# A change to a kernel

A Trainium2 kernel in raw Bass. Each change is traced through the code before it is run; then its result is given, and at the end why.

## The inputs

From the reference program:

~~~python
kernel_name = 'mk_adaln_ffn_d4_seqx_r8_fb1cd3'
~~~

The reference program's inputs, by name, type and shape:

~~~text
x: float32 [4, 256, 256]
fside_BxSxS_0: float32 [4, 256, 256]
cond_512: float32 [4, 64]
L0_cond_w: float32 [256]
L0_cond_u: float32 [256]
L0_ffn_w_gate: float32 [1024, 256]
L0_ffn_w_up: float32 [1024, 256]
L0_ffn_w_down: float32 [256, 1024]
L1_cond_w: float32 [256]
L1_cond_u: float32 [256]
L1_ffn_rw1: float32 [256, 128]
L1_ffn_rw2: float32 [128, 8]
L1_ffn_w1: float32 [8, 256, 1024]
L1_ffn_b1: float32 [8, 1024]
L1_ffn_w2: float32 [8, 1024, 256]
L1_ffn_b2: float32 [8, 256]
L2_cond_w: float32 [256]
L2_cond_u: float32 [256]
L2_ffn_wq_gate: int32 [704, 256]
L2_ffn_s_gate: float32 [704]
L2_ffn_wq_up: int32 [704, 256]
L2_ffn_s_up: float32 [704]
L2_ffn_wq_down: int32 [256, 704]
L2_ffn_s_down: float32 [256]
L3_cond_w: float32 [256]
L3_cond_u: float32 [256]
L3_ffn_ln_w: float32 [256]
L3_ffn_ln_b: float32 [256]
L3_ffn_W1: float32 [1024, 256]
L3_ffn_b1: float32 [1024]
L3_ffn_W2: float32 [256, 1024]
L3_ffn_b2: float32 [256]
~~~

## The kernel

This version passes the check below. Parts that the changes do not touch are left out, as marked.

~~~python
from contextlib import ExitStack
import concourse.bass as bass
from concourse import mybir
P = 128
ALU = mybir.AluOpType
ACT = mybir.ActivationFunctionType
F32 = mybir.dt.float32
BF16 = mybir.dt.bfloat16
I32 = mybir.dt.int32
I16 = mybir.dt.int16
U32 = mybir.dt.uint32
AX = mybir.AxisListType
MAGIC = 1.5 * 2.0 ** 23
def bass_adaln_ffn_stack(nc: bass.Bass, A, out: bass.AP):
    B, S, C = A["x_bsc"].shape[0], 256, 256
    NT = B * S
    T = NT // P
    KC = C // P
    L = 4
    H0 = 1024
    HC0 = H0 // P
    E = A["moe_w1"].shape[0]
    HI = A["moe_w1"].shape[2]
    IC = HI // P
    HC2 = A["q_gateT"].shape[1] // P
# ... lines 26 to 29 left out
    RING = 3
    TILES = (2 * NT + E) // P + E
    with ExitStack() as ctx:
        def sb(name, shape, dt=F32):
            return ctx.enter_context(nc.sbuf_tensor(name, shape, dt))
# ... lines 35 to 38 left out
        ek = sb("ek", [P, KC, NT])
        ekv = sb("ekv", [P, KC, NT])
        g = sb("g", [P, 2, KC, NT])
        y1 = sb("y1", [P, T, C])
        scr = sb("scr", [P, 7360])
        nf, nb, df, db, gv = (scr[:, i * NT:(i + 1) * NT] for i in range(5))
        decay = scr[:, 5 * NT:6 * NT + 1]
        template = scr[:, 6 * NT + 8:7 * NT + 9]
        ratio = sb("ratio", [P, 2, KC, NT])
        yT = sb("yT", [P, KC, NT])
        big = sb("big", [P, 16384])
        small = sb("small", [P, 1200])
        wu = sb("wu", [P, 2, L, KC])
        ew = sb("ew", [P, L, KC])
        cond = sb("cond", [P, B, A["cond"].shape[1]])
        tf = sb("tf", [P, 4, B])
        identf = sb("identf", [P, P])
        identb = sb("identb", [P, P], BF16)
        pick = sb("pick", [P, P], BF16)
        onesf = sb("onesf", [P, P])
        magic = sb("magic", [P, 2])
        w3T = sb("w3T", [P, 2, KC * H3], BF16)
        ps = [ctx.enter_context(nc.psum_tensor(f"bank{i}", [P, 512], F32)) for i in range(8)]
        wgu = big[:, 0:4096].rearrange("p (m k h) -> p m k h", m=2, k=KC)
        wd = big[:, 4096:6144].rearrange("p (c n) -> p c n", c=HC0)
        wgu_t = big[:, 6144:8192].bitcast(BF16).rearrange("p (m k h) -> p m k h", m=2, k=KC)
        wd_t = big[:, 8192:9216].bitcast(BF16).rearrange("p (c n) -> p c n", c=HC0)
        z = big[:, 9216:13312].rearrange("p (t h) -> p t h", t=4)
# ... lines 67 to 73 stand in the diff
        r0 = [big[:, 13312:14336], big[:, 14336:15360], yT[:, 0], yT[:, 0]]
        swept = [(df, db, nf, nb), (yT[:, 0], yT[:, 1], big[:, 11264:12288], big[:, 12288:13312])]
        swept += [swept[0], swept[0]]
        gv0 = [gv, big[:, 15360:16384], gv, gv]
        decay0 = [decay, big[:, 9216:9216 + NT + 1], decay, decay]
        silu0 = big[:, 15360:16384].rearrange("p (b n) -> p b n", b=2)
        W2_AT = KC * HI
        EW = W2_AT + IC * C
        hT = [yT[:, k].rearrange("p (c t) -> p c t", c=IC) for k in range(2)]
        W1_AT = RING * EW + NT
        b1r = big[0:E, W1_AT:W1_AT + HI]
        b1s = big[:, W1_AT + W2_AT:W1_AT + W2_AT + IC * TILES].rearrange("p (c j) -> p c j", c=IC)
        w1c = [w3T[:].rearrange("p m n -> p (m n)").bitcast(F32), big[:, W1_AT:W1_AT + W2_AT], y1[:].rearrange("p t c -> p (t c)")]
        gcT = big[0:2 * E, RING * EW:RING * EW + NT]
        yr = [y1[:], g[:, 0].rearrange("p k (a c) -> p (k a) c", c=C)]
        qgu = scr[:, 0:3072].rearrange("p (m k h) -> p m k h", m=2, k=KC)
        qd = scr[:, 3072:4608].rearrange("p (c n) -> p c n", c=HC2)
        sdrow = scr[:, 4608:4864]
# ... lines 92 to 112 left out
        w3nat = [ek[:].rearrange("p k t -> p (k t)"), ekv[:].rearrange("p k t -> p (k t)")]
        w3q = v[:].rearrange("p k t -> p (k t)").bitcast(BF16).rearrange("p (m n) -> p m n", m=2)
# ... lines 115 to 127 left out
        xg = sb("xg", [P, 3, C])
        ygT = sb("ygT", [P, 2, KC, P])
        nident = ygT[:, 0, 0]
        yo = sb("yo", [P, 2, C])
        squares0 = [xg[:, j // 2].bitcast(BF16)[:, (j % 2) * C:(j % 2 + 1) * C] for j in range(6)] + \
# ... lines 133 to 139 stand in the diff
        cand = small[:, 256:320].rearrange("p (t e) -> p t e", t=T)
        mask = small[:, 320:448].rearrange("p (t k e) -> p t k e", t=T, k=2)
        nmask = small[:, 448:576].rearrange("p (t k e) -> p t k e", t=T, k=2)
        top = small[:, 576:592].rearrange("p (k t) -> p k t", k=2)
        idx = small[:, 592:608].rearrange("p (k t) -> p k t", k=2)
        act_e = small[:, 608:624].rearrange("p (k e) -> p k e", k=2)
        iota_e = small[:, 624:632]
        iota99 = small[:, 632:640]
        rmax = small[:, 640:648]
        rsum = small[:, 648:656]
        gc = small[:, 656:784].rearrange("p (t m e) -> p t m e", t=T, m=2)
        tmp64 = small[:, 784:848].rearrange("p (t e) -> p t e", t=T)
        rt = sb("rt", [P, 6, T * E])
# ... lines 153 to 159 stand in the diff
        tbase = small[:, 88:96]
        iota_t = sb("iota_t", [P, TILES])
        tcmp = sb("tcmp", [P, TILES, E])
        ex3 = small[:, 864:1120].rearrange("p (k n) -> p k n", k=4)
        ex_w = [ex3, tcmp[:].rearrange("p t e -> p (t e)").rearrange("p (k n) -> p k n", k=3)]
        te_ = sb("te_", [P, 3, TILES])
        table = sb("table", [P, 2 * TILES + E], I32)
        crow = sb("crow", [P, E])
        crow_f = sb("crow_f", [P, 1])
        crow_i = sb("crow_i", [P, 1], U32)
        sgu = small[:, 848:860].rearrange("p (m c) -> p m c", m=2)
        st3 = small[:, 1120:1168].rearrange("p (t s) -> p t s", t=T)
# ... lines 172 to 187 stand in the diff
        ld_yr = [sem(f"ld_yr_{i}") for i in range(T)]
        block = ctx.enter_context(nc.Block())
        turns = ["x0"]
        for p in range(G):
            turns += [(p, c) for c in range(HC2)]
# ... lines 193 to 213 left out
        def transpose_w3(pe, te):
            pe.wait_ge(s["w3q"], 2)
            for b in range(4):
                bank = ps[b][:].bitcast(BF16)
                for j in range(8):
                    if b < 2:
                        src = w3q[:, 0, j * C + b * P:j * C + (b + 1) * P]
                    else:
                        c, k = 4 * (b - 2) + j // 2, j % 2
                        src = w3q[:, 1, k * H3:(k + 1) * H3].rearrange("p (i r) -> p r i", r=HC3)[:, c]
# ... lines 224 to 226 left out
        def _(sp):
# ... lines 228 to 230 left out
            sp.dma_start(v[:, 0], kT[:, 0]).then_inc(s["ld_v"], 16)
            sp.dma_start(v[:, 1], kT[:, 1]).then_inc(s["ld_v1"], 16)
            for m, n in enumerate(("gateT", "upT")):
                sp.dma_start(wgu[:, m], A[n].rearrange("(k p) h -> p k h", p=P)).then_inc(s["ld_wgu"], 16)
            sp.dma_start(wd, A["downT"].rearrange("(c p) n -> p c n", p=P)).then_inc(s["ld_wd"], 16)
            sp.dma_start(x[:], A["x_bsc"].rearrange("b (s p) c -> p (b s) c", p=P)).then_inc(s["ld_x"], 16)
            sp.dma_start(rw1[:], A["rw1"].rearrange("(k p) n -> p k n", p=P)).then_inc(s["ld_router"], 16)
            sp.dma_start(rw2[:], A["rw2"]).then_inc(s["ld_router"], 16)
# ... lines 239 to 246 stand in the diff
                if e == RING:
                    sp.wait_ge(s["table_ready"], 1)
                if e >= RING:
                    last = sp.value_load(table[0:1, 2 * TILES + e - RING:2 * TILES + e - RING + 1], min_val=1, max_val=TILES)
                    sp.wait_ge(s["ps2_ready"], last)
                at = (e % RING) * EW
                sp.dma_start(big[:, at:at + W2_AT].rearrange("p (k i) -> p k i", k=KC),
                             A["moe_w1"][e].rearrange("(k p) i -> p k i", p=P)).then_inc(s["ld_w"], 16)
# ... lines 255 to 263 left out
        def _(pool):
            gp = nc.gpsimd
            steps = [0]
            def link(ins):
                steps[0] += 1
                ins.then_inc(s["pool_step"], 1)
                pool.wait_ge(s["pool_step"], steps[0])
# ... lines 271 to 276 left out
            gp.memset(magic[:, 0:1], MAGIC)
            gp.memset(magic[:, 1:2], -MAGIC)
            gp.memset(pexp, -0.5)
            for w in (decay0[0], decay0[1], template):
                gp.memset(w[:, 0:NT + 1:S], 0.0)
# ... lines 282 to 288 stand in the diff
                             pattern=[[1, P]], channel_multiplier=-1)
            gp.memset(reset.rearrange("p (e t) -> p e t", t=T)[:, :, 0:1], 0.0).then_inc(s["iota_done"], 1)
            link(gp.affine_select(out=identf[:], in_=identf[:], compare_op=ALU.not_equal, fill=1.0, base=0,
                                  pattern=[[-1, P]], channel_multiplier=1))
# ... lines 293 to 317 stand in the diff
            pool.wait_ge(s["ld_l3rows"], 16 * 5)
            link(gp.tensor_copy(br, brf))
            link(gp.tensor_tensor(brf[64:P], brf[64:P], br[64:P], ALU.subtract))
            link(gp.tensor_copy(br[64:P], brf[64:P]))
# ... lines 322 to 336 stand in the diff
            for i in range(T):
                for k in range(2):
                    gp.indirect_dma_start(out=yr[k][:, i], out_offset=None, in_=YG,
                                          in_offset=bass.IndirectOffsetOnAxis(ap=posi[:, k, i:i + 1], axis=0))\
                      .then_inc(ld_yr[i], 16)
# ... lines 342 to 344 left out
        def _(act):
            sc = nc.scalar
            steps = [0]
            def link(ins):
                steps[0] += 1
                ins.then_inc(s["act_step"], 1)
                act.wait_ge(s["act_step"], steps[0])
# ... lines 352 to 373 left out
            def ternary(m):
                src = wgu[:, m] if m < 2 else wd
# ... lines 376 to 381 left out
            for b in range(B):
                ins = sc.activation(decay[:, b * S + 1:(b + 1) * S], tf[:, 2, b:b + 1].to_broadcast([P, S - 1]), ACT.Copy,
                                    scale=ew[:, 0, 0:1])
# ... lines 385 to 394 left out
            for m in range(3):
                src = wgu[:, m] if m < 2 else wd
# ... lines 397 to 421 left out
            for i in range(T):
                sc.activation(y0t[:, i], y0t[:, i], ACT.Identity, bias=magic[:, 0:1],
                              scale=kq[:, i:i + 1]).then_inc(s["q_magic"], 1)
            decay_of(3)
            def silu(i):
                for h in range(2):
# ... lines 428 to 431 left out
                    sc.activation(silu0[:, n % 2], ps[6 - 2 * (n % 2)][:], ACT.Silu,
                                  scale=fx[:, 0, i:i + 1]).then_inc(s["silu_ready"], 1)
# ... lines 434 to 438 left out
            def offset(i):
                act.wait_ge(s["scale2"], i // 2 + 1)
                sc.activation(z[:, i % 4], z[:, i % 4], ACT.Identity, bias=magic[:, 0:1],
                              scale=kq[:, i:i + 1]).then_inc(s["q2_magic"], 1)
# ... lines 443 to 474 left out
            for h in range(2):
                for k in range(KC):
                    act.wait_ge(s["y1_tr"], 2 * h + k + 1)
                    sc.activation(yT[:, k, h * 512:(h + 1) * 512], ps[4 + 2 * h + k][:], ACT.Copy).then_inc(s["yT_ready"], 1)
            for h in range(2):
                act.wait_ge(s["rh_ready"], h + 1)
                sc.activation(hrT[:, h * 512:(h + 1) * 512], ps[h][:], ACT.Gelu).then_inc(s["rh_gelu"], 1)
            act.wait_ge(s["lg_shift"], 1)
# ... lines 483 to 502 stand in the diff
                    act.wait_ge(s["ps1_ready"], 2 * (j - 1))
                sc.activation(ygT[:, j % 2].rearrange("p k t -> p (k t)"), ps[0][:, 0:C], ACT.Copy).then_inc(s["xt_copy"], 1)
            def gelu_tile(j):
                if j >= 2:
                    act.wait_ge(s["ps2_ready"], j - 1)
                for c in range(IC):
# ... lines 509 to 512 left out
                    if c % 4 == 3:
                        ins.then_inc(s["h1_ready"], 1)
            def store_yo(j):
                act.wait_ge(s["ps2_ready"], j + 1)
                if j >= 2:
                    act.wait_ge(yg_stored[j % 2], 16 * (j // 2))
# ... lines 519 to 530 stand in the diff
                              A["w3b"].rearrange("(c p) k -> p c k", p=P)).then_inc(s["ld_w3"], 16)
            def load_l2():
                for m, n in enumerate(("q_gateT", "q_upT")):
                    act.dma_start(qgu[:, m].bitcast(I32), A[n].rearrange("(k p) h -> p k h", p=P)).then_inc(s["ld_l2"], 16)
                act.dma_start(qd.bitcast(I32), A["q_downT"].rearrange("(c p) n -> p c n", p=P)).then_inc(s["ld_l2"], 16)
            def load_rows():
                act.wait_ge(s["ratio_ready"], 4)
                for dst, n in ((sdrow, "s_down"), (lnw, "ln_w"), (lnb, "ln_b"), (brf[:, 0:H3], "b3a"), (brf[:, H3:H3 + C], "b3b")):
                    act.dma_start(dst, A[n].unsqueeze(0).to_broadcast([P, A[n].shape[0]])).then_inc(s["ld_l3rows"], 16)
# ... lines 540 to 556 stand in the diff
                sc.activation(w3T[:, 1, (b - 2) * 1024:(b - 1) * 1024], ps[b][:].bitcast(BF16), ACT.Copy).then_inc(s["w3_copy2"], 1)
            for b in range(2, 4):
                act.wait_ge(s["r3_tr"], b + 1)
                sc.activation(r3t[:, 2 * b:2 * b + 2].rearrange("p t c -> p (t c)"), ps[4 + b][:], ACT.Copy).then_inc(s["r3_copy2"], 1)
            def sigmoid_l2(p):
                act.wait_ge(s["xt2_tr"], p + 1)
# ... lines 563 to 569 left out
            def silu_l2(p, c):
# ... lines 571 to 574 left out
                sc.activation(silu2[n % 3], bank_of((p, c))[:, 0:256], ACT.Silu,
                              scale=sgu[:, 0, c:c + 1]).then_inc(s["silu2_ready"], 1)
# ... lines 577 to 633 left out
        def _(dve):
            ve = nc.vector
            steps = [0]
            def link(ins):
                steps[0] += 1
                ins.then_inc(s["dve_step"], 1)
                dve.wait_ge(s["dve_step"], steps[0])
# ... lines 641 to 658 left out
            def sweep(n, of_den, back=None):
# ... lines 660 to 669 left out
                src = (ek if of_den else ekv)[:, k]
                fwd, bwd = swept[n][0:2] if of_den else swept[n][2:4]
                if not back:
                    ve.tensor_tensor_scan(fwd, decay0[n][:, 0:NT], src, 0.0, ALU.mult, ALU.add).then_inc(s["swept"], 1)
# ... lines 674 to 683 left out
                ve.tensor_tensor(gv0[n], g[:, n // KC, n % KC], v[:, n % KC], ALU.mult).then_inc(s["gv0_ready"], 1)
# ... lines 685 to 695 left out
            def y0_of(n):
# ... lines 697 to 701 left out
                ins.then_inc(s["num_used"], 1)
                dve.wait_ge(s["num_used"], n + 1)
                dve.wait_ge(s["sx_ready"], B)
                yk = y0t[:, :, n * P:(n + 1) * P]
                ve.tensor_tensor(yk, yk, d.rearrange("p (t c) -> p t c", t=T), ALU.mult).then_inc(s["y0_ready"], 1)
            def rt1_of(n, b, src):
# ... lines 708 to 772 stand in the diff
            sweep(0, False)
            sweep(1, True)
            make_ekv(1)
            dve.wait_ge(s["wabs_sum"], 1)
            link(ve.tensor_scalar(wmean, ps[7][:, 0:3], 1.0 / (C * H0), 1e-5, ALU.mult, ALU.max))
            ve.reciprocal(wscale, wmean).then_inc(s["wscale_ready"], 1)
# ... lines 779 to 790 left out
            for h in range(2):
                ve.tensor_reduce(amax[:, 4 * h:4 * h + 4], y0t[:, 4 * h:4 * h + 4], AX.X, ALU.max,
                                 apply_absolute_value=True).then_inc(s["stat_max"], 1)
# ... lines 794 to 823 left out
            def amax_z(i):
                dve.wait_ge(s["z_ready"], 2 * i + 2)
                ve.tensor_reduce(amax[:, i:i + 1], z[:, i % 4], AX.X, ALU.max,
                                 apply_absolute_value=True).then_inc(s["amax2"], 1)
            def floor_n3(h):
                dve.wait_ge(s["den_ps"], 4 + h)
                ve.tensor_scalar(dc[1][:, h * 512:(h + 1) * 512], ps[3][:], 1e-8, None, ALU.max).then_inc(s["n3_taken"], 1)
# ... lines 831 to 891 left out
                ve.tensor_tensor(yb, yb, rt1[:, 2 * b:2 * b + 2], ALU.mult).then_inc(s["y1_ready"], 1)
# ... lines 893 to 899 left out
            ve.tensor_tensor(lg, l_ps, rmax.unsqueeze(2).to_broadcast([P, T, E]), ALU.subtract).then_inc(s["lg_shift"], 1)
# ... lines 901 to 914 left out
            ve.tensor_tensor(msum.rearrange("p (e t) -> p t e", t=T), mask[:, :, 0], mask[:, :, 1], ALU.add).then_inc(s["masks_ready"], 1)
# ... lines 916 to 924 left out
            link(ve.tensor_tensor(tbase, tend, nti, ALU.subtract))
            link(ve.tensor_scalar(tbase, tbase, float(P), None, ALU.mult))
            link(ve.scalar_tensor_tensor(slot, offs, 1.0, tbase.unsqueeze(2).to_broadcast([P, E, T]), ALU.add, ALU.add))
            for k in range(2):
# ... lines 929 to 934 stand in the diff
            link(ve.tensor_scalar(te_[:, 0], te_[:, 0], float(E - 1), None, ALU.min))
            link(ve.tensor_scalar(te_[:, 1], te_[:, 0], float(RING), -float(RING), ALU.is_ge, ALU.mult))
            link(ve.tensor_scalar(te_[:, 2], te_[:, 0], 2.0 * RING, -float(RING), ALU.is_ge, ALU.mult))
            link(ve.tensor_tensor(te_[:, 1], te_[:, 1], te_[:, 2], ALU.add))
# ... lines 939 to 946 stand in the diff
            gate, coef = gc[:, :, 1], gc[:, :, 0]
            ve.tensor_tensor(gate, mask[:, :, 0], top[:, 0].unsqueeze(2).to_broadcast([P, T, E]), ALU.mult)
            link(ve.tensor_tensor(tmp64, mask[:, :, 1], top[:, 1].unsqueeze(2).to_broadcast([P, T, E]), ALU.mult))
            link(ve.tensor_tensor(gate, gate, tmp64, ALU.add))
            link(ve.tensor_reduce(act_e, ps[3][:, 128:128 + 2 * T * E].rearrange("p (t k e) -> p k e t", t=T, k=2), AX.X, ALU.add))
            link(ve.tensor_scalar(act_e, act_e, 1.0, None, ALU.min))
            for k in range(2):
                link(ve.tensor_tensor(nmask[:, :, k], nmask[:, :, k], act_e[:, k].unsqueeze(1).to_broadcast([P, T, E]), ALU.mult))
                link(ve.tensor_tensor(nmask[:, :, k], nmask[:, :, k], top[:, k].unsqueeze(2).to_broadcast([P, T, E]), ALU.mult))
            link(ve.tensor_tensor(coef, nmask[:, :, 0], nmask[:, :, 1], ALU.add))
            ve.tensor_tensor(gate, gate, coef, ALU.add).then_inc(s["gate_ready"], 1)
            def block_scales(n=64, ex3=ex3):
                link(ve.tensor_scalar(ex3[:, 0, 0:n].bitcast(I32), ex3[:, 0, 0:n].bitcast(I32), 0x7F800000, None, ALU.bitwise_and))
# ... lines 960 to 1005 stand in the diff
            for b in range(2):
                dve.wait_ge(s["r3_tr"], b + 1)
                ve.tensor_copy(r3t[:, 2 * b:2 * b + 2].rearrange("p t c -> p (t c)"), ps[4 + b][:]).then_inc(s["r3_copy"], 1)
            dve.wait_ge(s["br_ready"], 1)
            ve.tensor_copy(b1t.rearrange("p (r i) -> p r i", r=HC3),
                           br[:, 0:H3].rearrange("p (i r) -> p r i", r=HC3)).then_inc(s["b1_ready"], 1)
# ... lines 1012 to 1015 left out
                ve.tensor_tensor(pair(x, p), pair(x, p), ps[bias_banks[p]][:], ALU.add).then_inc(s["bias_added"], 1)
# ... lines 1017 to 1020 left out
                    ve.scalar_tensor_tensor(x[:, i], yr[1][:, i], top[:, 1, i:i + 1], x[:, i], ALU.mult, ALU.add).then_inc(s["l1_done"], 1)
# ... lines 1022 to 1024 left out
                ve.tensor_tensor(yT[:, :, c], yT[:, :, c], ratio[:, 0, :, c], ALU.mult).then_inc(s["y2T_ready"], 1)
# ... lines 1026 to 1035 left out
                ve.tensor_tensor(pair(x, p), pair(x, p), ps[3][:], ALU.add).then_inc(s["x_l2"], 1)
# ... lines 1037 to 1040 left out
                ve.tensor_tensor(pair(res, p), y3[p % 2], pair(r3t, p), ALU.mult).then_inc(s["y3_ready"], 1)
# ... lines 1042 to 1048 left out
                ve.tensor_scalar(ss[:, 2 * p:2 * p + 2], mv3[:, 2 * p:2 * p + 2, 1], 1e-5, None, ALU.add).then_inc(s["var3"], 1)
# ... lines 1050 to 1098 left out
                ve.tensor_tensor(x[:, i], x[:, i], ob2, ALU.add).then_inc(s["x_done"], 1)
# ... lines 1100 to 1147 left out
        def _(pe):
# ... lines 1149 to 1274 left out
            for h in range(2):
# ... lines 1276 to 1278 left out
                ins.then_inc(s["rh_ready"], 1)
            for i in range(T):
                pe.wait_ge(s["rh_gelu"], i // 4 + 1)
                ins = te.matmul(ps[2][:, i * E:(i + 1) * E], hrT[:, tile_cols(i)], rw2[:], start=True, stop=True)
            ins.then_inc(s["logits"], 1)
            pe.wait_ge(s["masks_ready"], 1)
# ... lines 1285 to 1297 stand in the diff
                    pe.wait_ge(s["xt_copy"], j)
                for k in range(KC):
                    ins = te.transpose(ps[0][:, k * P:(k + 1) * P], xg[:, j % 3, k * P:(k + 1) * P], identf[:])
                ins.then_inc(s["xt_ready"], 1)
            def down_tile(j, at):
                pe.wait_ge(s["h1_ready"], 2 * j + 2)
                if j >= 2:
                    pe.wait_ge(s["yo_ready"], j - 1)
                for c in range(IC):
                    ins = te.matmul(ps[5 + 2 * (j % 2)][:, 0:C], hT[j % 2][:, c], big[:, bass.ds(at + (W2_AT + c * C), C)],
                                    start=(c == 0), stop=(c == IC - 1))
                ins.then_inc(s["ps2_ready"], 1)
# ... lines 1310 to 1316 stand in the diff
            for j in range(TILES):
                at = pe.value_load(table[0:1, j:j + 1], min_val=0, max_val=(RING - 1) * EW)
                pe.wait_ge(s["w1_ready"], j + 1)
                pe.wait_ge(s["xt_copy"], j + 1)
                if j >= 2:
                    pe.wait_ge(s["h1_ready"], 2 * (j - 1))
                for c in range(IC):
                    for k in range(KC):
                        ins = te.matmul(ps[1 + 2 * (j % 2) + c // 4][:, (c % 4) * P:(c % 4 + 1) * P],
                                        w1c[j % 3][:, k * HI + c * P:k * HI + (c + 1) * P], ygT[:, j % 2, k], start=(k == 0), stop=(k == KC - 1))
                    if c % 4 == 3:
                        ins.then_inc(s["ps1_ready"], 1)
                if j + 1 < TILES:
# ... lines 1330 to 1335 stand in the diff
            pe.wait_ge(s["ratio_ready"], 4)
            pe.wait_ge(s["yo_ready"], TILES)
            ratio_to_tokens(3, 4, s["r3_tr"])
            pe.wait_ge(s["w3_copy"], 2)
            pe.wait_ge(s["w3_copy2"], 2)
            pe.wait_ge(s["r3_copy"], 2)
# ... lines 1342 to 1347 stand in the diff
                    ins.then_inc(s["bias_ready"], 1)
            def x_to_channels(p):
                pe.wait_ge(s["l1_done"], 2 * p + 2)
                if freed(f"x{p}"):
                    of, count = freed(f"x{p}")
# ... lines 1353 to 1448 left out
def kernel(**inputs):
# ... lines 1450 to 1453 left out
    B, S, C = a["x"].shape
# ... lines 1455 to 1488 left out
    A = {n[3:]: nc.dram_tensor(n, w.shape, mybir.dt.from_np(w.dtype), kind="ExternalInput").ap()
# ... lines 1490 to 1494 left out
~~~

## The check

Each version is built for the chip and then run in the instruction-level simulator with its race detector on. The run must end, and the outputs must be finite and agree with the reference within bounds. A version can fail by a data race, a semaphore race, a deadlock, NaN or inf, wrong values, a read of memory that it has not written, or a refusal by the build. The simulator fills memory that was never written with NaN and refuses most reads of bytes that still belong to an earlier tile.

## Change 1, to the kernel above

~~~diff
--- before.py
+++ after.py
@@ -67,7 +67,6 @@
         q0T = big[:, 13312:14336].bitcast(BF16).rearrange("p (k t) -> p k t", k=KC)
         q2T = [big[:, w:w + 512].bitcast(BF16).rearrange("p (c t) -> p c t", c=HC0) for w in (14336, 14848)]
         squares = yT[:, 1, 0:512].bitcast(BF16)
-        den = [df, nf]
         y0t = ratio[:, 0].rearrange("p k t -> p (k t)").rearrange("p (t c) -> p t c", t=T)
         rt1 = ratio[:, 1].rearrange("p k t -> p (k t)").rearrange("p (t c) -> p t c", t=T)
         dc = [w3T[:, k].bitcast(F32) for k in range(2)]
@@ -133,7 +132,7 @@
                    [yo[:, 0].bitcast(BF16)[:, j * C:(j + 1) * C] for j in range(2)]
         zeros = sb("zeros", [P, C])
         tri = sb("tri", [P, P])
-        XG = nc.dram_tensor("slot_rows", (TILES * P, C), F32, kind="Internal").ap()
+        Y1 = nc.dram_tensor("token_rows", (1 + NT, C), F32, kind="Internal").ap()
         YG = nc.dram_tensor("slot_outputs", (TILES * P, C), F32, kind="Internal").ap()
         lg = small[:, 128:192].rearrange("p (t e) -> p t e", t=T)
         pr = small[:, 192:256].rearrange("p (t e) -> p t e", t=T)
@@ -153,7 +152,15 @@
         msum, incl, offs, slot, reset, ctiles = (rt[:, i] for i in range(6))
         posf = small[:, 96:112].rearrange("p (k t) -> p k t", k=2)
         posi = sb("posi", [P, 2, T], U32)
-        iota_p = sb("iota_p", [P, 1])
+        iota_p = sb("iota_p", [P, 2])
+        iota_r = sb("iota_r", [P, P], BF16)
+        iota_i = sb("iota_i", [P, 2, T], BF16)
+        slot_of = sb("slot_of", [P, 3, 2 * T])
+        in_slot = yT[:, 0].bitcast(BF16).rearrange("p (n q) -> p n q", n=2 * T)
+        in_tile = yT[:, 1, 0:T * TILES].bitcast(BF16).rearrange("p (n j) -> p n j", n=2 * T)
+        holds = yT[:, 1, 256:256 + T * 2 * TILES].bitcast(BF16).rearrange("p (n m j) -> p n m j", n=2 * T, m=2)
+        rowf = sb("rowf", [P, 2, TILES])
+        rowi = sb("rowi", [P, TILES], U32)
         of_tile = sb("of_tile", [P, TILES])
         nti = small[:, 72:80]
         tend = small[:, 80:88]
@@ -172,16 +179,15 @@
         mv3 = small[:, 1168:1184].rearrange("p (t s) -> p t s", t=T)
         pexp = small[:, 1184:1192]
         hrT = db
-        NAMES = """zeroed zero_fill ld_sgu ld_v ld_small ld_w ld_w3 ld_cb y1_ready y1_tr cum_ready pos_ready
-            table_ready crow_ready scattered xt_ready xt_copy h1_ready ld_b2
+        NAMES = """zeroed ld_sgu ld_v ld_small ld_w ld_w3 ld_cb y1_ready y1_tr cum_ready pos_ready
+            table_ready crow_ready xt_ready xt_copy h1_ready ld_b2
             yo_ready ld_v1 ld_wgu ld_wd ld_x ld_router ld_l2 ld_l3rows consts iota_done
             act_step dve_step pool_step tf_sum tf_ready tf2_ready decay_ready sx_ready ek_raw ek_ready ekv_ready clamped euk_ready
-            den_ready den_sum num_sum scanned inv_ready gv_ready gv_used ratio_ready gv0_ready swept den_ps num_ps dc_ready n3_taken r0_ready num_used wabs wabs_sum wscale_ready w_ternary y0_ready
+            ratio_ready gv0_ready swept den_ps num_ps dc_ready n3_taken r0_ready num_used wabs wabs_sum wscale_ready w_ternary y0_ready
             stat_sq stat_max stat_tok pow_ready scale_ready q_magic q_tr qT_ready gu_ready
             silu_ready z_ready sq2 amax2 rms2_in rms2_pow scale2 q2_magic q2_tr q2T_ready
-            down_ready x_l0 sig1 yT_ready rh_ready rh_gelu logits lg_shift lg_exp masks_ready             gate_ready gcT_tr gcT_ready ps1_ready ps2_ready bias_ready l1_done w3exp
-            w3q w3t w3_copy l2_int xt2_tr sig2 y2T_ready gu2_ready silu2_ready h2_ready down2 x_l2             r3_tr r3_copy sig3 y3_ready var3 pow3 hq3 hq3_tr hq3T u3_ready a3_ready g3_ready q3_ready
-            q3_tr q3T_ready d3_ready ob_ready x_done stored w3_copy2 r3_copy2 bias_added br_ready b1_ready ld_b1 b1_turned b1s_ready w1_ready""".split()
+            down_ready x_l0 sig1 yT_ready rh_ready rh_gelu logits lg_shift lg_exp masks_ready             gate_ready gcT_tr gcT_ready ps1_ready ps2_ready bias_ready l1_done             w3q w3t w3_copy l2_int xt2_tr sig2 y2T_ready gu2_ready silu2_ready h2_ready down2 x_l2             r3_tr r3_copy sig3 y3_ready var3 pow3 hq3 hq3_tr hq3T u3_ready a3_ready g3_ready q3_ready
+            q3_tr q3T_ready d3_ready ob_ready x_done stored w3_copy2 r3_copy2 bias_added br_ready b1_ready ld_b1 b1_turned b1s_ready w1_ready y1_stored a_ready b_ready rows_ps rows_ready ek_free zero_row""".split()
         s = {n: sem(n) for n in NAMES}
         ld_xg = [sem(f"ld_xg_{i}") for i in range(3)]
         yg_stored = [sem(f"yg_stored_{i}") for i in range(2)]
@@ -239,8 +245,7 @@
             sp.dma_start(cb[E:2 * E, :], A["moe_b2"]).then_inc(s["ld_b2"], 16)
             sp.dma_start(sgu, A["s_gu"]).then_inc(s["ld_sgu"], 16)
             sp.wait_ge(s["zeroed"], 1)
-            sp.dma_start(XG.rearrange("(n p) c -> p n c", p=P),
-                         zeros[:].unsqueeze(1).to_broadcast([P, TILES, C])).then_inc(s["zero_fill"], 16)
+            sp.dma_start(Y1[0:1, :], zeros[0:1, :]).then_inc(s["zero_row"], 16)
             sp.wait_ge(s["x_l0"], T)
             sp.dma_start(b1r, A["moe_b1"]).then_inc(s["ld_b1"], 16)
             for e in range(E):
@@ -282,7 +287,13 @@
             link(gp.iota(cand[:, 0, :].bitcast(I32), pattern=[[1, E]], base=0, channel_multiplier=0))
             gp.tensor_copy(iota_e, cand[:, 0, :].bitcast(I32))
             link(gp.iota(crow_i[:].bitcast(I32), pattern=[[0, 1]], base=0, channel_multiplier=1))
-            gp.tensor_copy(iota_p[:], crow_i[:].bitcast(I32))
+            gp.tensor_copy(iota_p[:, 0:1], crow_i[:].bitcast(I32))
+            link(gp.iota(rowi[:, 0:1].bitcast(I32), pattern=[[0, 1]], base=1, channel_multiplier=1))
+            gp.tensor_copy(iota_p[:, 1:2], rowi[:, 0:1].bitcast(I32))
+            link(gp.iota(xg[:, 0, 0:P].bitcast(I32), pattern=[[1, P]], base=0, channel_multiplier=0))
+            gp.tensor_copy(iota_r[:], xg[:, 0, 0:P].bitcast(I32))
+            link(gp.iota(xg[:, 1, 0:2 * T].bitcast(I32), pattern=[[0, 2], [1, T]], base=0, channel_multiplier=0))
+            gp.tensor_copy(iota_i[:], xg[:, 1, 0:2 * T].bitcast(I32).rearrange("p (k t) -> p k t", k=2))
             link(gp.iota(table[:, 0:TILES], pattern=[[1, TILES]], base=0, channel_multiplier=0))
             gp.tensor_copy(iota_t[:], table[:, 0:TILES])
             gp.affine_select(out=tri[:], in_=tri[:], compare_op=ALU.is_gt, fill=0.0, base=0,
@@ -293,25 +304,24 @@
             gp.affine_select(out=nident, in_=nident, compare_op=ALU.not_equal, fill=-1.0, base=0,
                              pattern=[[-1, P]], channel_multiplier=1)
             gp.tensor_copy(identb[:], identf[:]).then_inc(s["consts"], 1)
-            def make_g(n):
-                l, k = (n // KC) % 2, n % KC
-                pool.wait_ge(s["euk_ready"], n + 1)
-                link(gp.tensor_tensor(g[:, l, k], g[:, l, k], ek[:, k], ALU.subtract))
-                gp.tensor_tensor(gv, g[:, l, k], v[:, k], ALU.mult).then_inc(s["gv_ready"], 1)
             def power(i, src_sem, n, dst, src, dst_sem):
                 pool.wait_ge(src_sem, n)
                 gp.tensor_tensor(dst, src, pexp[:, 0:dst.shape[1]], ALU.pow).then_inc(dst_sem, 1)
             power(0, s["stat_tok"], 1, r_, ss, s["pow_ready"])
             for q in range(T // 2):
                 power(q, s["rms2_in"], q + 1, r_[:, 2 * q:2 * q + 2], ss[:, 2 * q:2 * q + 2], s["rms2_pow"])
-            make_g(4)
-            pool.wait_ge(s["pos_ready"], 1)
-            pool.wait_ge(s["y1_ready"], T // 2)
-            pool.wait_ge(s["zero_fill"], 16)
-            for i in range(T):
-                for k in range(2):
-                    gp.indirect_dma_start(out=XG, out_offset=bass.IndirectOffsetOnAxis(ap=posi[:, k, i:i + 1], axis=0),
-                                          in_=y1[:, i], in_offset=None).then_inc(s["scattered"], 16)
+            for b in range(T // 2):
+                pool.wait_ge(s["y1_ready"], b + 1)
+                gp.dma_start(Y1[1 + 2 * b * P:1 + (2 * b + 2) * P, :].rearrange("(t p) c -> p t c", p=P),
+                             y1[:, 2 * b:2 * b + 2]).then_inc(s["y1_stored"], 16)
+            pool.wait_ge(s["y1_stored"], 16 * (T // 2))
+            pool.wait_ge(s["zero_row"], 16)
+            pool.wait_ge(s["rows_ready"], 1)
+            for j in range(TILES):
+                if j >= 3:
+                    pool.wait_ge(s["xt_ready"], j - 2)
+                gp.indirect_dma_start(out=xg[:, j % 3], out_offset=None, in_=Y1,
+                                      in_offset=bass.IndirectOffsetOnAxis(ap=rowi[:, j:j + 1], axis=0)).then_inc(ld_xg[j % 3], 16)
             link(gp.memset(pick[:], 0.0))
             for row in (0, 64, 96):
                 link(gp.memset(pick[row:row + 1, :], 1.0))
@@ -322,15 +332,10 @@
             link(gp.tensor_tensor(brf[96:P], brf[96:P], br[96:P], ALU.subtract))
             gp.tensor_copy(br[96:P], brf[96:P]).then_inc(s["br_ready"], 1)
             pool.wait_ge(s["br_ready"], 1)
-            for m in range(2):
-                pool.wait_ge(s["w3exp"], m + 1)
-                w3v = w3nat[m].rearrange("p (n j) -> p n j", j=32)
-                half = ex_w[m][:, 1].unsqueeze(2).to_broadcast([P, 64, 32])
-                link(gp.tensor_tensor(w3v, w3v, half, ALU.add))
-                gp.tensor_tensor(w3q[:, m].rearrange("p (n j) -> p n j", j=32), w3v, half, ALU.subtract).then_inc(s["w3q"], 1)
             for b in range(2):
                 pool.wait_ge(yg_stored[b], 16 * (TILES // 2))
             pool.wait_ge(s["crow_ready"], 1)
+            pool.wait_ge(s["pos_ready"], 1)
             pool.wait_ge(s["ratio_ready"], 4)
             gp.indirect_dma_start(out=cb[0:E, :], out_offset=None, in_=YG,
                                   in_offset=bass.IndirectOffsetOnAxis(ap=crow_i[0:E, :], axis=0)).then_inc(s["ld_cb"], 16)
@@ -483,20 +488,24 @@
             sc.activation(pr, lg, ACT.Exp).then_inc(s["lg_exp"], 1)
             for n in range(4, 2 * L):
                 euk(n)
-            for h in range(2):
+            def copy_gcT(h):
                 act.wait_ge(s["gcT_tr"], h + 1)
-                sc.activation(gcT[:, h * 512:(h + 1) * 512], ps[4 + h][0:2 * E, :], ACT.Copy).then_inc(s["gcT_ready"], 1)
-            act.wait_ge(s["den_ready"], 1)
-            link(sc.activation(ratio[:, 1, 0], den[0], ACT.Ln))
-            sc.activation(ratio[:, 1, 0], ratio[:, 1, 0], ACT.Exp, scale=-1.0).then_inc(s["inv_ready"], 1)
+                sc.activation(gcT[:, h * 512:(h + 1) * 512], ps[6][0:2 * E, :], ACT.Copy).then_inc(s["gcT_ready"], 1)
+            def copy_w1(j):
+                at = act.value_load(table[0:1, j:j + 1], min_val=0, max_val=(RING - 1) * EW)
+                landed = act.value_load(table[0:1, TILES + j:TILES + j + 1], min_val=32, max_val=32 * E)
+                act.wait_ge(s["ld_w"], landed)
+                if j >= 3:
+                    act.wait_ge(s["ps1_ready"], 2 * (j - 3) + 2)
+                elif j == 2:
+                    act.wait_ge(s["y1_stored"], 16 * (T // 2))
+                sc.activation(w1c[j % 3], big[:, bass.ds(at, W2_AT)], ACT.Copy).then_inc(s["w1_ready"], 1)
+            act.wait_ge(s["table_ready"], 1)
+            copy_w1(0)
             act.wait_ge(s["b1_turned"], 1)
-            sc.activation(b1s, ps[6][:, 0:IC * TILES].rearrange("p (c j) -> p c j", c=IC), ACT.Copy).then_inc(s["b1s_ready"], 1)
+            sc.activation(b1s, ps[5][:, 0:IC * TILES].rearrange("p (c j) -> p c j", c=IC), ACT.Copy).then_inc(s["b1s_ready"], 1)
+            copy_w1(1)
             sc.preload_act_table(ACT.Gelu)
-            act.wait_ge(s["scattered"], 16 * 2 * T)
-            def load_xg(j):
-                if j >= 3:
-                    act.wait_ge(s["xt_ready"], j - 2)
-                act.dma_start(xg[:, j % 3], XG[j * P:(j + 1) * P, :]).then_inc(ld_xg[j % 3], 16)
             def copy_xT(j):
                 act.wait_ge(s["xt_ready"], j + 1)
                 if j >= 2:
@@ -519,12 +528,10 @@
                 sc.activation(yo[:, j % 2], ps[5 + 2 * (j % 2)][:, 0:C], ACT.Copy).then_inc(s["yo_ready"], 1)
                 act.wait_ge(s["yo_ready"], j + 1)
                 act.dma_start(YG[j * P:(j + 1) * P, :], yo[:, j % 2]).then_inc(yg_stored[j % 2], 16)
-            for j in range(3):
-                load_xg(j)
             act.wait_ge(s["b1s_ready"], 1)
             copy_xT(0)
             def load_w3():
-                act.wait_ge(s["swept"], 17)
+                act.wait_ge(s["ek_free"], 1)
                 act.dma_start(w3nat[0].rearrange("p (c k) -> p c k", c=HC3),
                               A["w3a"].rearrange("(p c) k -> p c k", c=HC3)).then_inc(s["ld_w3"], 16)
                 act.dma_start(w3nat[1].rearrange("p (c k) -> p c k", c=KC),
@@ -540,17 +547,19 @@
             for j in range(TILES):
                 if j == 15:
                     load_w3()
+                elif j == 17:
+                    load_rows()
                 elif j == 18:
-                    load_rows()
-                elif j == 19:
                     load_l2()
                 gelu_tile(j)
                 if j + 1 < TILES:
                     copy_xT(j + 1)
-                if j + 3 < TILES:
-                    load_xg(j + 3)
+                if j + 2 < TILES:
+                    copy_w1(j + 2)
                 if j >= 1:
                     store_yo(j - 1)
+                if j in (1, 2):
+                    copy_gcT(j - 1)
             store_yo(TILES - 1)
             for b in range(2, 4):
                 act.wait_ge(s["w3t"], b + 1)
@@ -708,65 +717,32 @@
                 c = slice((n % KC) * P, (n % KC + 1) * P)
                 return ve.scalar_tensor_tensor(rt1[:, 2 * b:2 * b + 2, c], dc[n % 2][:, b * 256:(b + 1) * 256].rearrange("p (t c) -> p t c", t=2),
                                                tf[:, 0, b:b + 1], src.rearrange("p (t c) -> p t c", t=2), ALU.mult, ALU.mult)
-            def scans(n, of_den):
+            def late_ratio(n):
                 l, k = n // KC, n % KC
-                if of_den:
-                    link(ve.tensor_scalar(decay[:], template[:], ew[:, l, k:k + 1], None, ALU.mult))
-                src, fwd, bwd = (ek, den[n % 2], db) if of_den else (ekv, ratio[:, l % 2, k], nb)
-                ve.tensor_tensor_scan(fwd, decay[:, 0:NT], src[:, k], 0.0, ALU.mult, ALU.add)
-                ins = ve.tensor_tensor_scan(bwd[:, ::-1], decay[:, NT:0:-1], src[:, k, ::-1], 0.0, ALU.mult, ALU.add)
-                link(ins)
-            def sums(n):
-                l, k = n // KC, n % KC
-                num = ratio[:, l % 2, k]
-                ve.tensor_tensor(den[n % 2], den[n % 2], db[:], ALU.add)
+                num, gk = ratio[:, l % 2, k], g[:, l % 2, k]
+                link(ve.tensor_scalar(decay[:], template[:], ew[:, l, k:k + 1], None, ALU.mult))
+                ve.tensor_tensor_scan(df, decay[:, 0:NT], ek[:, k], 0.0, ALU.mult, ALU.add)
+                ve.tensor_tensor_scan(db[:, ::-1], decay[:, NT:0:-1], ek[:, k, ::-1], 0.0, ALU.mult, ALU.add)
+                ve.tensor_tensor_scan(num, decay[:, 0:NT], ekv[:, k], 0.0, ALU.mult, ALU.add)
+                ve.tensor_tensor_scan(nb[:, ::-1], decay[:, NT:0:-1], ekv[:, k, ::-1], 0.0, ALU.mult, ALU.add)
+                dve.wait_ge(s["euk_ready"], n + 1)
+                link(ve.tensor_tensor(gk, gk, ek[:, k], ALU.subtract))
+                ins = ve.tensor_tensor(gv, gk, v[:, k], ALU.mult)
+                if n == 2 * L - 1:
+                    ins.then_inc(s["ek_free"], 1)
+                link(ve.tensor_tensor(df, df, db[:], ALU.add))
                 link(ve.tensor_tensor(num, num, nb[:], ALU.add))
-                dve.wait_ge(s["gv_ready"], n - 3)
-                link(ve.tensor_tensor(den[n % 2], den[n % 2], g[:, l % 2, k], ALU.add))
-                ve.tensor_scalar(den[n % 2], den[n % 2], 1e-8, None, ALU.max).then_inc(s["den_ready"], 1)
-                ve.tensor_tensor(num, num, gv, ALU.add).then_inc(s["gv_used"], 1)
-            def finish_ratio(n, factor):
-                l, k = n // KC, n % KC
-                num = ratio[:, l % 2, k]
-                if n == 4:
-                    dve.wait_ge(s["gv_used"], 1)
+                link(ve.tensor_tensor(df, df, gk, ALU.add))
+                if n == 2 * L - 1:
+                    dve.wait_ge(s["ek_free"], 1)
+                link(ve.tensor_tensor(num, num, gv, ALU.add))
+                link(ve.tensor_scalar(df, df, 1e-8, None, ALU.max))
+                link(ve.reciprocal(df, df))
                 for b in range(B):
                     c = slice(b * S, (b + 1) * S)
-                    ins = ve.scalar_tensor_tensor(num[:, c], den[n % 2][:, c], factor[:, b:b + 1], num[:, c],
-                                                  ALU.mult, ALU.mult)
+                    ins = ve.scalar_tensor_tensor(num[:, c], df[:, c], tf[:, 3, b:b + 1], num[:, c], ALU.mult, ALU.mult)
                 ins.then_inc(s["ratio_ready"], 1)
                 dve.wait_ge(s["ratio_ready"], n - 3)
-            def newton_ratio(n):
-                dve.wait_ge(s["inv_ready"], 1)
-                d, r = den[n % 2], ratio[:, 1, 0]
-                link(ve.tensor_tensor(d, d, r, ALU.mult))
-                link(ve.scalar_tensor_tensor(d, d, 2.0, r, ALU.subtract, ALU.mult))
-                finish_ratio(n, tf[:, 0])
-            def ratio_step(n, step):
-                l, k = n // KC, n % KC
-                num, gk, d = ratio[:, l % 2, k], g[:, l % 2, k], den[n % 2]
-                if step < 2:
-                    scans(n, step == 0)
-                elif step == 2:
-                    dve.wait_ge(s["euk_ready"], n + 1)
-                    link(ve.tensor_tensor(gk, gk, ek[:, k], ALU.subtract))
-                    ve.tensor_tensor(gv, gk, v[:, k], ALU.mult)
-                    ins = ve.tensor_tensor(d, d, db[:], ALU.add)
-                    if n == 2 * L - 1:
-                        ins.then_inc(s["swept"], 1)
-                        dve.wait_ge(s["swept"], 17)
-                    else:
-                        link(ins)
-                elif step == 3:
-                    link(ve.tensor_tensor(d, d, gk, ALU.add))
-                    link(ve.tensor_scalar(d, d, 1e-8, None, ALU.max))
-                    link(ve.reciprocal(d[:, 0:512], d[:, 0:512]))
-                elif step == 4:
-                    link(ve.tensor_tensor(num, num, nb[:], ALU.add))
-                    link(ve.reciprocal(d[:, 512:1024], d[:, 512:1024]))
-                elif step == 5:
-                    link(ve.tensor_tensor(num, num, gv, ALU.add))
-                    finish_ratio(n, tf[:, 3])
             sweep(0, True)
             make_ekv(0)
             make_gv(0)
@@ -929,6 +905,18 @@
                 link(ve.tensor_tensor(tmp64, mask[:, :, k], slot.rearrange("p (e t) -> p t e", t=T), ALU.mult))
                 link(ve.tensor_reduce(posf[:, k], tmp64, AX.X, ALU.add))
             ve.tensor_copy(posi[:], posf).then_inc(s["pos_ready"], 1)
+            flat = posf.rearrange("p k t -> p (k t)")
+            link(ve.tensor_scalar(slot_of[:, 0], flat, 1.0 / P, -0.5 + 1.0 / 256, ALU.mult, ALU.add))
+            link(ve.tensor_scalar(slot_of[:, 0], slot_of[:, 0], MAGIC, MAGIC, ALU.add, ALU.subtract))
+            ve.scalar_tensor_tensor(slot_of[:, 1], slot_of[:, 0], -float(P), flat, ALU.mult, ALU.add)
+            link(ve.tensor_tensor(in_tile, iota_t[:].unsqueeze(1).to_broadcast([P, 2 * T, TILES]),
+                                  slot_of[:, 0].unsqueeze(2).to_broadcast([P, 2 * T, TILES]), ALU.is_equal))
+            ve.tensor_tensor(holds[:, :, 0], in_tile, iota_i[:].rearrange("p k t -> p (k t)").unsqueeze(2).to_broadcast([P, 2 * T, TILES]), ALU.mult)
+            ve.tensor_scalar(holds[:, :, 1], in_tile, iota_p[:, 1:2], None, ALU.mult).then_inc(s["b_ready"], 1)
+            for k in range(2):
+                c = slice(k * T, (k + 1) * T)
+                ve.tensor_tensor(in_slot[:, c], iota_r[:].unsqueeze(1).to_broadcast([P, T, P]),
+                                 slot_of[:, 1, c].unsqueeze(2).to_broadcast([P, T, P]), ALU.is_equal).then_inc(s["a_ready"], 1)
             link(ve.tensor_tensor(tcmp[:], iota_t[:].unsqueeze(2).to_broadcast([P, TILES, E]),
                                   tend.unsqueeze(1).to_broadcast([P, TILES, E]), ALU.is_ge))
             link(ve.tensor_reduce(te_[:, 0], tcmp[:], AX.X, ALU.add))
@@ -939,8 +927,12 @@
             link(ve.tensor_tensor(te_[:, 1], te_[:, 1], te_[:, 0], ALU.add))
             ve.tensor_scalar(table[:, 0:TILES], te_[:, 1], float(EW), None, ALU.mult)
             ve.tensor_scalar(table[:, TILES:2 * TILES], te_[:, 0], 32.0, 32.0, ALU.mult, ALU.add)
-            ve.tensor_scalar(of_tile[:], te_[:, 0], iota_p[:], None, ALU.is_equal)
+            ve.tensor_scalar(of_tile[:], te_[:, 0], iota_p[:, 0:1], None, ALU.is_equal)
             ve.tensor_copy(table[:, 2 * TILES:], tend).then_inc(s["table_ready"], 1)
+            dve.wait_ge(s["rows_ps"], 1)
+            link(ve.tensor_copy(rowf[:, 0], ps[6][:, TILES:2 * TILES]))
+            link(ve.scalar_tensor_tensor(rowf[:, 1], ps[6][:, 0:TILES], float(P), rowf[:, 0], ALU.mult, ALU.add))
+            ve.tensor_copy(rowi[:], rowf[:, 1]).then_inc(s["rows_ready"], 1)
             link(ve.tensor_tensor(crow[:], tbase, identf[:, 0:E], ALU.mult))
             link(ve.tensor_reduce(crow_f[:], crow[:], AX.X, ALU.add))
             ve.tensor_copy(crow_i[:], crow_f[:]).then_inc(s["crow_ready"], 1)
@@ -960,46 +952,22 @@
                 link(ve.tensor_scalar(ex3[:, 0, 0:n], ex3[:, 0, 0:n], 2.0 ** -120, None, ALU.max))
                 ve.tensor_scalar(ex3[:, 1, 0:n], ex3[:, 0, 0:n], MAGIC / 64.0, None, ALU.mult)
                 return ve.tensor_scalar(ex3[:, 2, 0:n], ex3[:, 0, 0:n], 127.0 / 64.0, None, ALU.mult)
-            def copy_w1(j):
-                at = dve.value_load(table[0:1, j:j + 1], min_val=0, max_val=(RING - 1) * EW)
-                landed = dve.value_load(table[0:1, TILES + j:TILES + j + 1], min_val=32, max_val=32 * E)
-                dve.wait_ge(s["ld_w"], landed)
-                if j >= 3:
-                    dve.wait_ge(s["ps1_ready"], 2 * (j - 3) + 2)
-                elif j == 1:
-                    dve.wait_ge(s["b1_turned"], 1)
-                elif j == 2:
-                    dve.wait_ge(s["scattered"], 16 * 2 * T)
-                ve.tensor_copy(w1c[j % 3], big[:, bass.ds(at, W2_AT)]).then_inc(s["w1_ready"], 1)
-            dve.wait_ge(s["table_ready"], 1)
-            copy_w1(0)
-            copy_w1(1)
-            scans(4, True)
-            scans(4, False)
-            sums(4)
-            newton_ratio(4)
-            for j in range(TILES):
-                if j + 2 < TILES:
-                    copy_w1(j + 2)
-                if j < 18:
-                    ratio_step(5 + j // 6, j % 6)
-                elif 19 <= j < 23:
-                    m = (j - 19) // 2
-                    w3v = w3nat[m].rearrange("p (n j) -> p n j", j=32)
-                    if j == 19:
-                        dve.wait_ge(s["ld_w3"], 32)
-                    if j % 2:
-                        link(ve.tensor_reduce(ex_w[m][:, 0], w3v, AX.X, ALU.max, apply_absolute_value=True))
-                        link(block_scales(64, ex_w[m]))
-                    else:
-                        ve.tensor_tensor(w3v, w3v, ex_w[m][:, 2].unsqueeze(2).to_broadcast([P, 64, 32]),
-                                         ALU.min).then_inc(s["w3exp"], 1)
-                elif j == 23:
-                    dve.wait_ge(s["ld_l2"], 48)
-                    ve.tensor_scalar(qgu, qgu.bitcast(I32), 128.0, None, ALU.subtract)
-                    dve.wait_ge(s["ld_l3rows"], 16 * 5)
-                    ve.scalar_tensor_tensor(qd, qd.bitcast(I32), 128.0, sdrow.unsqueeze(1).to_broadcast([P, HC2, C]),
-                                            ALU.subtract, ALU.mult).then_inc(s["l2_int"], 1)
+            for n in range(4, 2 * L):
+                late_ratio(n)
+            dve.wait_ge(s["ld_w3"], 32)
+            for m in range(2):
+                w3v = w3nat[m].rearrange("p (n j) -> p n j", j=32)
+                half = ex_w[m][:, 1].unsqueeze(2).to_broadcast([P, 64, 32])
+                link(ve.tensor_reduce(ex_w[m][:, 0], w3v, AX.X, ALU.max, apply_absolute_value=True))
+                link(block_scales(64, ex_w[m]))
+                link(ve.tensor_tensor(w3v, w3v, ex_w[m][:, 2].unsqueeze(2).to_broadcast([P, 64, 32]), ALU.min))
+                link(ve.tensor_tensor(w3v, w3v, half, ALU.add))
+                ve.tensor_tensor(w3q[:, m].rearrange("p (n j) -> p n j", j=32), w3v, half, ALU.subtract).then_inc(s["w3q"], 1)
+            dve.wait_ge(s["ld_l2"], 48)
+            ve.tensor_scalar(qgu, qgu.bitcast(I32), 128.0, None, ALU.subtract)
+            dve.wait_ge(s["ld_l3rows"], 16 * 5)
+            ve.scalar_tensor_tensor(qd, qd.bitcast(I32), 128.0, sdrow.unsqueeze(1).to_broadcast([P, HC2, C]),
+                                    ALU.subtract, ALU.mult).then_inc(s["l2_int"], 1)
             for b in range(2):
                 dve.wait_ge(s["w3t"], b + 1)
                 ve.tensor_copy(w3T[:, 0, b * 1024:(b + 1) * 1024], ps[b][:].bitcast(BF16)).then_inc(s["w3_copy"], 1)
@@ -1285,13 +1253,21 @@
             te.matmul(ps[3][:, 0:T * E], tri[:], msum, start=True, stop=True)
             te.matmul(ps[3][:, T * E:2 * T * E], onesf[:], msum, start=True, stop=True)
             te.matmul(ps[3][:, 128:128 + 2 * T * E], onesf[:], small[:, 320:448], start=True, stop=True).then_inc(s["cum_ready"], 1)
-            pe.wait_ge(s["gate_ready"], 1)
-            for i in range(T):
-                ins = te.transpose(ps[4 + i // 4][0:2 * E, (i % 4) * P:(i % 4 + 1) * P],
-                                   gc[:, i].rearrange("p m e -> p (m e)"), identf[:])
-                if i % 4 == 3:
-                    ins.then_inc(s["gcT_tr"], 1)
-            pe.wait_ge(s["gcT_ready"], 2)
+            pe.wait_ge(s["b_ready"], 1)
+            for n in range(2 * T):
+                pe.wait_ge(s["a_ready"], n // T + 1)
+                ins = te.matmul(ps[6][:, 0:2 * TILES], in_slot[:, n], holds[:, n].rearrange("p m j -> p (m j)"),
+                                start=(n == 0), stop=(n == 2 * T - 1))
+            ins.then_inc(s["rows_ps"], 1)
+            def turn_gates(h):
+                pe.wait_ge(s["gate_ready"], 1)
+                if h:
+                    pe.wait_ge(s["gcT_ready"], 1)
+                else:
+                    pe.wait_ge(s["rows_ready"], 1)
+                for i in range(4):
+                    ins = te.transpose(ps[6][0:2 * E, i * P:(i + 1) * P], gc[:, 4 * h + i].rearrange("p m e -> p (m e)"), identf[:])
+                ins.then_inc(s["gcT_tr"], 1)
             def x_transpose(j):
                 pe.wait_ge(ld_xg[j % 3], 16 * (j // 3 + 1))
                 if j >= 1:
@@ -1310,7 +1286,7 @@
             pe.wait_ge(s["table_ready"], 1)
             pe.wait_ge(s["ld_b1"], 16)
             for c in range(IC):
-                ins = te.matmul(ps[6][:, c * TILES:(c + 1) * TILES], b1r[:, c * P:(c + 1) * P], of_tile[0:E, :], start=True, stop=True)
+                ins = te.matmul(ps[5][:, c * TILES:(c + 1) * TILES], b1r[:, c * P:(c + 1) * P], of_tile[0:E, :], start=True, stop=True)
             ins.then_inc(s["b1_turned"], 1)
             x_transpose(0)
             before = None
@@ -1330,6 +1306,8 @@
                     x_transpose(j + 1)
                 if j >= 1:
                     down_tile(j - 1, before)
+                if j in (1, 2):
+                    turn_gates(j - 1)
                 before = at
             down_tile(TILES - 1, before)
             transpose_w3(pe, te)
@@ -1342,6 +1320,7 @@
             pe.wait_ge(s["r3_copy2"], 2)
             pe.wait_ge(s["ld_b2"], 16)
             pe.wait_ge(s["ld_cb"], 16)
+            pe.wait_ge(s["gcT_ready"], 2)
             for i in range(T):
                 ins = te.matmul(ps[bias_banks[i // 2]][:, (i % 2) * C:(i % 2 + 1) * C], gcT[:, tile_cols(i)], cb[:], start=True, stop=True)
                 if i % 2:
~~~

### Trace

1. Hunks in order.
- `den` goes.
- `XG` becomes `Y1`, shape (1+NT, C).
- New `iota_r`, `iota_i`, `slot_of`, `rowf`, `rowi`; `in_slot`, `in_tile`, `holds` alias `yT`.
- Semaphores added: `y1_stored`, `a_ready`, `b_ready`, `rows_ps`, `rows_ready`, `ek_free`, `zero_row`.
- SP zeroes only `Y1[0:1]`.
- Pool: new iotas, staged in `rowi`, `xg[:, 0]`, `xg[:, 1]`.
- Pool: `make_g` and the scatter go; `y1` is stored to `Y1`, `xg` is gathered by `rowi`.
- Pool: w3 rounding goes; wait on `pos_ready` added.
- ACT: `copy_gcT` reads `ps[6]`; `copy_w1` moves here; `b1s` reads `ps[5]`; `load_w3` waits `ek_free`; loads shift to j = 17, 18.
- DVE: `late_ratio` replaces the stepped ratio; one-hot tables; `rowi`; w3 rounding.
- PE: row matmul into `ps[6]`, `turn_gates`, b1 matmul into `ps[5]`, wait `gcT_ready` 2.

2. Numbers. `NT` = 1024 (`yT[:, 0]` stands beside 1024-column slices in `r0`), T = 8, E = 8, IC = 8, HI = 1024, `W2_AT` = 2048, EW = 4096, TILES = 2056 // 128 + 8 = 24. `W1_AT` = 12288 + 1024 = 13312. So `b1r` = `big[0:8, 13312:14336]`, `w1c[1]` = `big[:, 13312:15360]`, `b1s` = `big[:, 15360:15552]`. `in_slot` is 2048 bf16 = 16 × 128; `in_tile` is 384 bf16 = 16 × 24; `holds` covers columns 256:640, 768 bf16 = 16 × 2 × 24. The shapes agree and do not overlap. SBUF grows by under 1 KiB; the total cannot be formed.

3. Index arithmetic. `slot_of[:, 0]` = round(pos/128 − 0.5 + 1/256). Remainder 0 gives tile − 0.496, remainder 127 gives tile + 0.496; both round to the tile. The matmul yields t in columns 0:24 and p+1 in columns 24:48, so `rowi` = 128·t + p + 1, matching the store at `Y1[1 + 2*b*P ...]`. Empty slots give 0, the zero row. Values up to 128 are exact in bf16. `rowf` reads one PSUM input per instruction, which is legal.

4. Does `copy_w1(1)` overwrite `b1r` early? It lost its own `b1_turned` wait, but ACT runs `act.wait_ge(s["b1_turned"], 1)` just before the `b1s` copy and `copy_w1(1)` follows it. That wait closes it. `copy_w1(2)` overwrites `y1` behind `y1_stored` 64, four stores of 16, the full count.

5. `ps[5]`. ACT's `b1s` read precedes `copy_w1(1)`. `down_tile(0)` writes `ps[5]` after `h1_ready` 2, raised by `gelu_tile(0)`, which follows `act.wait_ge(s["b1s_ready"], 1)`. The earlier `yT` copy out of `ps[5]` feeds the router matmuls; their wait is in left-out lines.

6. `ps[6]`. Row matmuls, then `rows_ps`, DVE reads, `rows_ready`, `turn_gates(0)`, `gcT_tr` 1, `copy_gcT(0)`, `gcT_ready` 1, `turn_gates(1)`. Each hand-over carries a wait. The tile loop uses banks 0, 1 to 4, 5 and 7, and 6 only through `turn_gates` and `copy_gcT`.

7. Is there a cycle? PE at j = 1 waits `gate_ready`, which DVE raises after `rows_ps`, already posted. ACT at j = 1 waits `gcT_tr` 1; PE needs `xt_copy` 2, `w1_ready` 2, `h1_ready` 2 and `xt_copy` 2 for `x_transpose(2)`, all issued by ACT at j = 0 or before. ACT at j = 2 waits `gcT_tr` 2 after `copy_gcT(0)`. Pool gather j waits `xt_ready` j − 2; j = 23 needs 21. `load_w3` at j = 15 needs `ek_free`; `late_ratio` needs only `euk_ready`, raised before the tile loop. `load_rows` needs `ratio_ready` 4, reached at n = 7. SP's expert loads wait `ps2_ready` as before, now consumed by ACT: `copy_w1(j + 2)` waits `ld_w` inside iteration j.

8. That last wait, tested. Take each expert with one tile: tile 3 is expert 3, whose load waits `ps2_ready` ≥ tend[0] = 1, `down_tile(0)`. ACT reaches `copy_w1(3)` at j = 1, after `gelu_tile(0)` and `gelu_tile(1)`. `down_tile(0)` needs `h1_ready` 2 and sits in PE's j = 1 after `x_transpose(2)`, which needs `xt_copy` 2. All are met. At j = 2, `copy_w1(4)` needs `down_tile(1)`, needing `yo_ready` none; at j = 3, `down_tile(2)` needs `yo_ready` 1 from `store_yo(0)` at j = 1. The chain advances.

9. `yT` reuse. DVE writes `in_tile`, `holds`, `in_slot` after the masks, which descend from `logits`, later on PE than the router's `yT` reads. `gelu_tile` overwrites `hT` = `yT` after `ps1_ready`, raised by matmuls later than the row matmuls; the Trainium skill, "TensorE: Matmul & The Clock Gate", states that matmuls finish in program order.

10. Unlinked DVE neighbours. `slot_of[:, 1]` has no increment, but the linked `in_tile` instruction follows before `in_slot` reads it; the removed `scans` relied on the same cover. `holds[:, :, 0]` is covered by `b_ready` on the next instruction. In `late_ratio` the four scans are covered by the linked `gk` subtraction. `gv` is written unlinked, then `link(df + db)` follows before `num + gv`. Does `link(... df, df, gk ...)` clash with the `gv` read of `gk`? Both read. `ratio_ready` is waited before the next `decay` write.

11. `ek_free`. It fires on the `gv` product of n = 7, after the linked subtraction, the last reader of `ek`, and after the `ekv` scans. ACT's own `exp_k` reads of `ek` come earlier on its queue and completed under `euk_ready` 8, which DVE waited on. `w3q` aliases `v` and is written after `ld_w3` 32. Closed by those waits.

12. Sign of the factor. n = 4 used `tf[:, 0]` after a Newton step giving (d·r − 2)·r, a negative reciprocal; n = 5 to 7 used `tf[:, 3]`. With a true reciprocal, `tf[:, 3]` is consistent if `tf[:, 0]` is its negation. The writer of `tf` is left out.

13. Pool's gather into `xg`. The iota staging in `xg` is read by copies followed by later linked instructions. `squares0` aliases `xg`; its users are layer 0 and are left out, while the gather waits `rows_ready`, downstream of layer 0. `ld_xg` has one semaphore per slot, and reuse waits `xt_ready`. The Pool iota write to `rowi` precedes `consts`.

14. Waits lost with `make_g(4)`: `euk_ready` 5 is now in `late_ratio(4)`. Lost with `gcT_ready` 2 on PE: it kept banks 4 and 5 from reuse, and no longer applies. `hrT` = `db` is overwritten by scans after `logits`. `scr` regions `qgu`, `qd` are loaded after `load_rows`' `ratio_ready` 4 on the same queue. The Pool `brf` work now follows all gathers, needing `ld_l3rows` from j = 17; no loop wait depends on it. `posi` is read behind the added `pos_ready` wait.

15. Weighing. No fault certain on every schedule was found. The riskiest new access is `copy_w1(1)` over `b1r`, closed by `act.wait_ge(s["b1_turned"], 1)`; next is the shared `ps[6]`, closed by `rows_ready` and `gcT_ready`. The residual risk is an unlinked same-engine pair or a bank user in left-out lines, which would show as a data race. The forecast is a pass.

Verdict before the run: it passes the check (chance of passing: 66 in 100).

### Result

The version failed with a data race.

~~~text
PsumBankConflict: PSUM bank conflict (core 0): PE WRITE(bank3) and the earlier DVE READ(bank3) both use PSUM bank 3, partitions 0-31, and nothing orders them: the earlier instruction is DVE instruction #211 and engine PE is only synchronized with DVE instructions through #204.
Prior Instruction I-2365 : DVE TensorReduce wait:S[dve_step]>=78 out=[dt.float32@small_set+608:[[1200, 128], [1, 16]]] in=[dt.float32@bank3_set+128:[[512, 128], [1, 16], [16, 8]]] op=AluOpType.add axis=AxisListType.X  update:S[dve_step]++1
Current Instruction I-3712 :  PE Matmult wait:S[xt_copy]>=2 out=[dt.float32@bank3_set:[[512, 128], [1, 128]]] in=[dt.float32@ygT_set+256:[[512, 128], [1, 128]], dt.float32@big_set+13312:[[16384, 128], [1, 128]]] start_tensor_calc=True stop_tensor_calc=False tile_size=(128, 128) tile_position=(0, 0) 
~~~

## Trying a fix

The current instruction is PE's matmul into bank 3, the first of tile j = 1, where `ps[1 + 2 * (j % 2) + c // 4]` gives `ps[3]`. The earlier one is DVE #211, the `act_e` reduction of `ps[3][:, 128:...]`. DVE #204 is `rows_ready`'s copy; three `crow` instructions, `gate`, `tmp64` and the `gate` add are #205 to #210. PE knows the former through the gathers, but not the latter. Formerly PE waited for `gate_ready`, raised after the reduction, before the tile loop. The change moved that wait into `turn_gates`, called at the end of j = 1. Step 14 looked only at banks 4 and 5. A repair can order PE behind `gate_ready` before bank 3 is rewritten; waiting directly before j = 1's matmuls leaves tile 0 free. No other printed bank shows this slip.

~~~diff
--- before.py
+++ after.py
@@ -1297,4 +1297,6 @@
                 if j >= 2:
                     pe.wait_ge(s["h1_ready"], 2 * (j - 1))
+                elif j == 1:
+                    pe.wait_ge(s["gate_ready"], 1)
                 for c in range(IC):
                     for k in range(KC):
~~~

`gate_ready` is raised after the `act_e` reduction on DVE, so the wait orders the bank 3 read before j = 1 writes it. DVE reaches it needing `rows_ps`, which PE posts before the loop, and no tile, so no cycle arises; later odd tiles follow in PE's order. The remaining risk is a second fault that this stop hid, in the later tiles or in the left-out bank users after the loop. A pass is more likely than not. Chance of passing: 75 in 100.

The patched version failed with a data race.

~~~text
RaceCondition: Serialization hazard (Pool instruction with Q7 core 4 reading SBUF partitions 64-79 then Pool instruction with Q7 core 0 reading SBUF partitions 64-79): the earlier instruction completes at semaphore $237 >= 128 and engine Pool has only waited for $237 >= 112 when the current instruction issues; two Q7 cores both reading, or both writing, the same 16 SBUF partitions at the same time can corrupt data and hang the Pool engine (seen on trn2 hardware). Make the Pool engine wait for the earlier instruction's completion before it issues the current one.
Earlier instruction:
[cut]
~~~

### A second try, on top of the first

The run passed the bank 3 point; that fault is gone and another it hid now shows. The earlier Pool instruction completes at 128 on $237, while Pool has waited for 112; both texts after that are cut. Eight gathers of 16 on one `ld_xg` slot total 128. The last, j = 21, 22 and 23, wait for `xt_ready` only up to 21, which proves gathers through j = 20, the seventh of its slot: 112. Their index reads of `rowi` on partitions 64-79 belong to core 4. The likely current instruction, `brf[64:P]` minus `br[64:P]`, starts at partition 64, so core 0 reads those partitions; the `br[96:P]` lines repeat it. `ld_l3rows`, issued at j = 17, proves none of the last three. Putting the gathers ahead of this work set it off. Pool must wait for all three slots.

~~~diff
--- before.py
+++ after.py
@@ -326,4 +326,6 @@
             for row in (0, 64, 96):
                 link(gp.memset(pick[row:row + 1, :], 1.0))
+            for j in range(3):
+                pool.wait_ge(ld_xg[j], 16 * (TILES // 3))
             pool.wait_ge(s["ld_l3rows"], 16 * 5)
             link(gp.tensor_copy(br, brf))
~~~

With 24 tiles each slot receives eight gathers, so 128 is exactly each semaphore's final count and can always be reached: all gathers are issued before the wait and need nothing later from Pool. That orders every index read before the instructions starting at partitions 64 and 96. No increment follows the counted ones. What remains is a further fault later on, in the w3 or layer 2 code not reached yet. Chance of passing: 77 in 100.

The patched version passed the check.

The pass confirms both waits together; nothing was run on a chip. The patch cures both faults; tile 1 now waits for the gates, and Pool's `brf` work for the last gathers. One claim is too wide: "every index read before the instructions starting at partitions 64 and 96". `gp.memset(pick[row:row + 1, :], 1.0)` starts there too and precedes the wait, but only writes. The further fault that the second try expected did not appear.

## Why change 1 failed

The first rule comes from the Trainium skill, "PSUM — Partial Sum Buffer": two engines on one bank and quadrant must be separated by a semaphore, or a collision error and wrong reads can follow when their accesses coincide. A chip is exposed when DVE lags far enough (not run), and c = 1 then overwrites columns 128:256, the very bytes read.

The second rule: a Pool compute instruction counts its Q7 cores from its operand's start partition, and the Trainium skill, "GPSIMD Engine Reference", states that consecutive Pool instructions are no barrier between cores. A gather whose Q7 cores read its index therefore has to be complete before a Pool instruction in which another core reads the same 16 partitions. Formerly ACT waited for `scattered` at its full count before the loop, and `load_rows` followed on that queue, so Pool's `ld_l3rows` wait also covered every scatter.

The trace in hindsight. Step 14 went wrong: "Lost with `gcT_ready` 2 on PE: it kept banks 4 and 5 from reuse, and no longer applies." The removed block also held `pe.wait_ge(s["gate_ready"], 1)`, which the step did not list. Those waits placed the whole tile loop after DVE's gate code, not only after the copies out of banks 4 and 5.

Step 6 noted "The tile loop uses banks 0, 1 to 4, 5 and 7" but used it only to clear `ps[6]`. Step 7 saw that PE now waits `gate_ready` at j = 1 and tested it only for a cycle.

Step 14 also saw that "The Pool `brf` work now follows all gathers", but asked only whether a loop wait depends on it, not whether the last gathers had completed. Step 13 checked the reuse of `xg` slots, which leaves the last gather of each slot without a wait on Pool.

The sizes of step 2 and the index arithmetic of step 3 recount correctly. Step 15 placed the remaining bank risk in left-out lines, but both accesses are printed, and its forecast of a pass was wrong. The trace named neither fault.

To carry over. When a PE wait on another engine moves from before a loop into a later trip, list every PSUM bank that the loop writes ahead of the new position, in the same trip too. For each bank, find the last earlier access by DVE or ACT, read or write, and the semaphore that still orders it, including accesses in lines the diff does not touch. When gathers or scatters issued by Pool are replaced or moved, check likewise that some wait orders Pool behind the last of them before a compute instruction in which another Q7 core reads the partitions that hold their index.
